# A change to a kernel

A Trainium2 kernel in raw Bass. Each change is traced through the code before it is run; then its result is given, and at the end why.

## The inputs

From the reference program:

~~~python
kernel_name = 'mk_seq_postln_d2_jaxref_r4_8d3733'
~~~

The reference program's inputs, by name, type and shape:

~~~text
L0_attn_x: float32 [16, 512, 256]
L0_attn_w_qkv: float32 [768, 256]
L0_attn_b_qkv: float32 [768]
L0_attn_w_out: float32 [256, 256]
L0_attn_b_out: float32 [256]
L0_ffn_gate_w: float32 [16, 256]
L0_ffn_w1: float32 [16, 256, 256]
L0_ffn_w2: float32 [16, 256, 256]
L0_ffn_shared_gu: float32 [512, 256]
L0_ffn_shared_down: float32 [256, 256]
L1_attn_Wq: float32 [256, 256]
L1_attn_bq: float32 [256]
L1_attn_Wk: float32 [256, 16]
L1_attn_bk: float32 [16]
L1_attn_Wv: float32 [256, 16]
L1_attn_bv: float32 [16]
L1_attn_Wo: float32 [256, 256]
L1_attn_bo: float32 [256]
L1_ffn_gate_w: float32 [8, 256]
L1_ffn_w_gate: float32 [8, 128, 256]
L1_ffn_w_up: float32 [8, 128, 256]
L1_ffn_w_down: float32 [8, 256, 128]
~~~

## The kernel

This version passes the check below. Parts that the changes do not touch are left out, as marked.

~~~python
from contextlib import ExitStack
import numpy as np
import concourse.bass as bass
from concourse import mybir
F32, F32R, BF16 = mybir.dt.float32, mybir.dt.float32r, mybir.dt.bfloat16
ALU, ACT, AX = mybir.AluOpType, mybir.ActivationFunctionType, mybir.AxisListType
P = 128
NB, S, D = 16, 512, 256
H, HD = 16, 16
TB = S // P
KC = D // P
HALF = HD // 2
GROUPS, GH = 4, 4
# ... lines 14 to 16 left out
LEAD = 7
SCALE = 1.0 / float(np.sqrt(HD))
LN_EPS, SUM_EPS = 1e-5, 1e-8
MASKED = -3.0e38
DMA = 16
def at(eng, sem, value):
    if not isinstance(value, int) or value > 0:
        eng.wait_ge(sem, value)
def at_most(value, most):
    return min(value, most) if isinstance(value, int) else value
def at_alone(eng, sem, value, passed):
    at(eng, sem, value)
    if not isinstance(value, int):
        eng.sem_inc(passed, 1)
class Chain:
    def __init__(self, eng, sem, per_two):
        self.eng, self.sem, self.n, self.per_two = eng, sem, 0, per_two
    def then(self, instruction, alone=None):
        self.n = self.n + 1
        instruction.then_inc(self.sem, 1)
        if alone:
            at_alone(self.eng, self.sem, self.n, alone)
# ... lines 39 to 44 left out
    before = chain.n if chain else 0
# ... lines 46 to 54 left out
def exists(b):
    return not isinstance(b, int) or 0 <= b < NB
# ... lines 57 to 62 left out
def load_split_weights(nc, sems, specs, stage, name):
# ... lines 64 to 66 left out
    half = stage.shape[1] // 2
    def staged(n, w):
        return stage[: w, (n % 2) * half:(n % 2) * half + size(n)]
    def size(n):
        return int(np.prod(specs[n][0].shape[1:]))
    with nc.Block() as block:
        @block.sync
        def _(sp):
            for n, (src, hi, lo) in enumerate(specs):
                at(sp, lo_done, n - 1)
                sp.dma_start(staged(n, src.shape[0]), src).then_inc(landed, DMA)
                sp.wait_ge(landed, DMA * (n + 1))
        @block.scalar
        def _(act):
            for n, (src, hi, lo) in enumerate(specs):
                act.wait_ge(landed, DMA * (n + 1))
                act.activation(hi, staged(n, src.shape[0]), ACT.Copy).then_inc(hi_done, 1)
        @block.vector
        def _(dve):
            for n, (src, hi, lo) in enumerate(specs):
                dve.wait_ge(hi_done, n + 1)
                dve.tensor_tensor(lo, staged(n, src.shape[0]), hi, ALU.subtract).then_inc(lo_done, 1)
def attention_layer(nc, sems, passed, name, causal, x_in, x_out, w_qkv, b_qkv, w_out, b_out, tables, ident_in):
    NQ = 4 if causal else 3
    NV = 2 if causal else 1
    NE = 3 if causal else 4
    PW = 1280 if causal else TB * S
    KVH = H if causal else 1
    parts = [(0, 0, 0, 0), (1, 0, 128, 1), (1, 384, 384, 3), (2, 0, 256, 2)] if causal else [
        (kb, 0, 0, kb) for kb in range(TB)]
    start_of = {kb: bank * S + col for bank, col, q0, kb in parts}
    width = {0: S, 1: S, 2: 256} if causal else {kb: S for kb in range(TB)}
    VC = D if causal else HD
    with ExitStack() as ctx:
        def sb(n, shape, dt=F32):
            return ctx.enter_context(nc.sbuf_tensor(f"{name}_{n}", shape, dt))
        def sem(n):
            return sems.enter_context(nc.semaphore(f"{name}_{n}"))
        q_dram = nc.dram_tensor(f"{name}_q_stacked", [NB, 2, HD, H, S], F32, kind="Internal").ap()
        k_dram = nc.dram_tensor(f"{name}_k_stacked", [NB, 2, HD, H, S], F32, kind="Internal").ap() if causal else None
        qs = sb("q_stack", [P, H, S], F32R)
        ks = sb("k_stack", [P, H if causal else 2, S], F32R)
        probs = sb("probs", [P, 2, GH, PW])
        vo = sb("v_ones", [P, 2, TB, KVH, 32])
        xn = sb("x_to_turn", [P, TB, D])
        xr = sb("x_residual", [P, TB, D])
        xt = [sb(f"xT_{p}", [P, KC, S], F32R) for p in ("hi", "lo")]
        qf = sb("q_projected", [P, 2, S])
        kf = sb("k_projected", [P, 2, S]) if causal else sb("k_projected", [HD, S])
        q_parts = sb("q_parts", [P, 2, 2, S], F32R)
        k_parts = sb("k_parts", [P, 2, 2, S], F32R) if causal else sb("k_parts", [HD, 2, S], F32R)
        mx = sb("row_max", [P, H * TB])
        mh = sb("max_parts", [GH * TB, 2, P], F32R)
        osb = sb("o_raw", [P, S])
        on = sb("o_normed", [P, TB, D])
        ot = [sb(f"oT_{p}", [P, KC, S], F32R) for p in ("hi", "lo")]
        den = sb("denominators", [P, 2, GH * TB])
        hb = sb("h", [P, 2, 2, D])
        stats = sb("stats", [P, 4, 6])
        mv = sb("mean_var", [P, 4, 2])
        veps = sb("var_eps", [P, 4])
        rstd = sb("rstd", [P, 4])
        mhalf = sb("minus_half", [P, 2])
        yo = sb("y_out", [P, TB, D])
        bo = sb("b_out", [P, D])
        ident = sb("identity", [P, P])
        QKC = 2 * D if causal else D + HD
        wqk = [sb(f"w_qk_{p}", [P, KC, QKC], F32R) for p in ("hi", "lo")]
        wv = [sb(f"w_v_{p}", [P, KC, VC], F32R) for p in ("hi", "lo")]
        wo = [sb(f"w_o_{p}", [P, KC, D], F32R) for p in ("hi", "lo")]
        bqk = sb("b_qk", [P, NQ])
        bv = sb("b_v", [P, VC])
        if causal:
            prods = sb("rope_products", [P, 4, S])
            rot = sb("rope_sums", [P, 2, S])
            cs = sb("cos_sin", [P, 2, S])
            mask = sb("causal_mask", [P, S], BF16)
            junk = sb("junk", [P, 2, S], BF16)
        def psum(n, banks):
            return ctx.enter_context(nc.psum_tensor(f"{name}_{n}", [P, banks, S], F32))
        m_ps = psum("ps_max", 2)
        e_ps = psum("ps_exp", NE)
        o_ps = psum("ps_o", 1)
        x0_ps = psum("ps_x0", 1)
        x1_ps = psum("ps_x1", 1) if causal else x0_ps
        const_landed, const_made = sem("const_landed"), sem("const_made")
        xn_landed, xr_landed, xr_biased = sem("xn_landed"), sem("xr_landed"), sem("xr_biased")
        q_written, k_written, max_landed = sem("q_written"), sem("k_written"), sem("max_landed")
        stack_landed = [sem(f"stack_landed_{g}") for g in range(GROUPS)]
        ks_landed, stored = sem("ks_landed"), sem("stored")
        m_scored, m_reduced, e_scored, e_exped, masked = (
            sem("m_scored"), sem("m_reduced"), sem("e_scored"), sem("e_exped"), sem("masked"))
        pv_done, o_evac, o_turned, o_normed = sem("pv_done"), sem("o_evac"), sem("o_turned"), sem("o_normed")
        mx_turned, mx_split = sem("mx_turned"), sem("mx_split")
        xt_turned, xt_hi, xt_split = sem("xt_turned"), sem("xt_hi"), sem("xt_split")
        qk_made, qk_evac, v_made, v_evac = sem("qk_made"), sem("qk_evac"), sem("v_made"), sem("v_evac")
        roped, summed = sem("roped"), sem("summed")
        q_hi, q_split, k_hi, k_split = sem("q_hi"), sem("q_split"), sem("k_hi"), sem("k_split")
        on_turned, on_hi, on_split = sem("on_turned"), sem("on_hi"), sem("on_split")
        y_made, y_evac, var_made, rstd_made, y_normed = (
            sem("y_made"), sem("y_evac"), sem("var_made"), sem("rstd_made"), sem("y_normed"))
        dve_order = sem("dve_order")
        dve_passed, pool_passed = passed
        stage = probs.rearrange("p a b c -> p (a b c)")[:, 0:4096]
        load_split_weights(nc, sems, [
            (w_qkv[0], *[w.rearrange("p c n -> p (c n)") for w in wqk]),
            (w_qkv[1], *[w.rearrange("p c n -> p (c n)") for w in wv]),
            (w_out, *[w.rearrange("p c n -> p (c n)") for w in wo]),
        ], stage, name)
        with nc.Block() as block:
            @block.sync
            def _(sp):
                loads = [(ident[:], ident_in), (bqk[:], b_qkv[0]), (bv[:], b_qkv[1]), (bo[:], b_out)]
                if causal:
                    loads += [(cs[:], tables[0])]
                for dst, src in loads:
                    sp.dma_start(dst, src).then_inc(const_landed, DMA)
                sp.wait_ge(const_landed, DMA * len(loads))
            @block.gpsimd
            def _(pool):
                pool.memset(mhalf[:], -0.5)
                pool.memset(vo[:], 0.0).then_inc(const_made, 1)
                pool.wait_ge(const_made, 1)
                pool.memset(vo[:, :, :, :, HD:HD + 1], 1.0)
                if causal:
                    pool.memset(mask[:], 0.0).then_inc(const_made, 1)
                    pool.wait_ge(const_made, 2)
                    pool.affine_select(out=mask[:], in_=mask[:], pattern=[[-1, S]], compare_op=ALU.is_ge,
                                       fill=MASKED, base=384, channel_multiplier=1)
            @block.vector
            def _(dve):
                dve.memset(ks[:].bitcast(F32), -1.0)
                dve.memset(qs[:].bitcast(F32), 0.0)
        def x_start(b, shared_bank):
            q = (qk_evac, at_most((b + 2) * NQ, NB * NQ))
            if isinstance(b, int) and b < 0:
                return q, q if shared_bank else (mx_split, 0)
            m = (mx_split, 1) if isinstance(b, int) and b == 0 else (o_normed, (b - 1) * GROUPS + 2)
            return (m, m) if shared_bank else (q, m)
        with nc.Block() as block:
            @block.tensor
            def _(pe):
                def body(b, par=None):
                    par = b % 2 if isinstance(b, int) else par
                    x0, x1 = x_start(b, not causal)
                    free = {"x0": x0, "x1": x1}
                    def bank(which, emptied):
                        k = which if causal else "x0"
                        at(pe, *free[k])
                        free[k] = emptied
                        return (x1_ps if which == "x1" else x0_ps)[:, 0, :]
# ... lines 218 to 235 stand in the diff
                            done = [p[0] for p in parts]
                            for i, (bk, col, q0, kb) in enumerate(parts):
                                n = (b * H + s) * NE + bk
                                if bk not in done[:i]:
                                    at(pe, e_exped, n - NE + 1)
                                kr = ks[:, s if causal else par, kb * P:(kb + 1) * P]
                                w = (S - q0) if causal else S
# ... lines 243 to 248 stand in the diff
                            pp = par if bp is b else 1 - par
                            if j == 0:
                                if causal:
                                    pe.wait_ge(masked, (bp * H) + gp * GH + GH)
                                else:
                                    pe.wait_ge(e_exped, (bp * H + gp * GH + GH) * NE)
                                pe.wait_ge(v_evac, (bp + 1) * NV)
                                at(pe, o_evac, G)
                            kb = j
                            q0 = kb * P if causal else 0
                            c0 = start_of[kb]
                            for hh in range(GH):
                                head = gp * GH + hh if causal else 0
                                mm = pe.matmul(o_ps[32 * hh:32 * hh + 32, 0, q0:S], vo[:, pp, kb, head, :],
                                               probs[:, gp % 2, hh, c0:c0 + S - q0], start=kb == 0, stop=kb == TB - 1)
                            if j == GH - 1:
                                mm.then_inc(pv_done, 1)
                        if s in (4, 6) and exists(b + 1) and (s - 4) // 2 < NV:
                            i = (s - 4) // 2
                            pe.wait_ge(xt_split, (b + 2) * KC)
                            ps = bank("x0", (v_evac, (b + 1) * NV + i + 1))
                            for t in range(TB // NV):
                                for c in range(KC):
                                    tok = slice((i * (TB // NV) + t) * P, (i * (TB // NV) + t + 1) * P)
                                    mm = product(pe, ps[:, t * VC:(t + 1) * VC], [x[:, c, tok] for x in xt],
                                                 [w[:, c, :] for w in wv], c == 0, c == KC - 1)
                            mm.then_inc(v_made, 1)
                        if s in (8, 9) and exists(b + 2):
                            c = s - 8
                            pe.wait_ge(xn_landed, (b + 3) * DMA)
                            ps = bank("x0", (xt_split, (b + 2) * KC + c + 1))
                            for t in range(TB):
                                mm = pe.transpose(ps[:, t * P:(t + 1) * P], xn[:, t, c * P:(c + 1) * P], ident[:])
                            mm.then_inc(xt_turned, 1)
                        if 10 <= s < 10 + NQ and exists(b + 2):
                            i = s - 10
                            pe.wait_ge(xt_split, (b + 3) * KC)
                            ps = bank("x0", (qk_evac, (b + 2) * NQ + i + 1))
                            n = P if causal or i < 2 else HD
                            for c in range(KC):
                                mm = product(pe, ps[0:n, :], [w[:, c, i * P:i * P + n] for w in wqk],
                                             [x[:, c, :] for x in xt], c == 0, c == KC - 1)
                            mm.then_inc(qk_made, 1)
                        if s % GH == 1:
                            bt, gt = (b, g + 1) if g + 1 < GROUPS else (b + 1, 0)
                            if exists(bt):
                                pe.wait_ge(m_reduced, (bt * H + gt * GH + GH) * TB)
                                ps = bank("x1", (mx_split, bt * GROUPS + gt + 1))
                                pe.transpose(ps[0:GH * TB, 0:P], mx[:, gt * GH * TB:(gt + 1) * GH * TB],
                                             ident[:]).then_inc(mx_turned, 1)
                        if s % GH == 2:
                            bt, gt = (b, g - 2) if g >= 2 else (b - 1, g + 2)
                            if exists(bt):
                                G = bt * GROUPS + gt
                                pe.wait_ge(o_evac, G + 1)
                                ps = bank("x1", (o_normed, G + 1))
                                for t in range(TB):
                                    mm = pe.transpose(ps[:, t * P:(t + 1) * P], osb[:, t * P:(t + 1) * P], ident[:])
                                mm.then_inc(o_turned, 1)
                        if s in (7, 8) and exists(b - 1):
                            c = s - 7
                            pe.wait_ge(o_normed, b * GROUPS)
                            ps = bank("x1", (on_split, (b - 1) * KC + c + 1))
                            for t in range(TB):
                                mm = pe.transpose(ps[:, t * P:(t + 1) * P], on[:, t, c * P:(c + 1) * P], ident[:])
                            mm.then_inc(on_turned, 1)
                        if s in (11, 12) and exists(b - 1):
                            i = s - 11
                            pe.wait_ge(on_split, b * KC)
                            ps = bank("x1", (y_evac, (b - 1) * 2 + i + 1))
                            for t in range(2):
                                for c in range(KC):
                                    tok = slice((2 * i + t) * P, (2 * i + t + 1) * P)
                                    mm = product(pe, ps[:, t * D:(t + 1) * D], [o[:, c, tok] for o in ot],
                                                 [w[:, c, :] for w in wo], c == 0, c == KC - 1)
                            mm.then_inc(y_made, 1)
                over_batches(pe, body, -2, (2, 14), NB)
            @block.scalar
            def _(act):
                def body(b, par=None):
                    for s in range(H):
                        g, j = divmod(s, GH)
                        if j == 0:
                            bt, gt = (b, g - 2) if g >= 2 else (b - 1, g + 2)
                            if exists(bt):
                                G = bt * GROUPS + gt
                                act.wait_ge(pv_done, G + 1)
                                at(act, o_turned, G)
                                act.activation(osb[:], o_ps[:, 0, :], ACT.Copy).then_inc(o_evac, 1)
                        if exists(b):
                            if j == 0:
                                at(act, pv_done, b * GROUPS + g - 1)
                            for c in range(NE):
                                act.wait_ge(e_scored, (b * H + s) * NE + c + 1)
                                act.activation(probs[:, g % 2, j, c * S:c * S + width[c]], e_ps[:, c, 0:width[c]],
                                               ACT.Exp, scale=SCALE).then_inc(e_exped, 1)
                        if s == 0 and exists(b + 1):
                            src = rot if causal else qf
                            if causal:
                                act.wait_ge(summed, (b + 1) * 2 + 1)
                            else:
                                act.wait_ge(qk_evac, (b + 1) * NQ + 2)
                            at(act, q_written, (b + 1) * DMA)
                            act.activation(q_parts[:, 0], src[:], ACT.Copy).then_inc(q_hi, 1)
                        if s == 2 and exists(b + 1):
                            if causal:
                                act.wait_ge(summed, (b + 1) * 2 + 2)
                                at(act, k_written, (b + 1) * DMA)
                                act.activation(k_parts[:, 0], rot[:], ACT.Copy).then_inc(k_hi, 1)
                            else:
                                act.wait_ge(qk_evac, (b + 2) * NQ)
                                at(act, ks_landed, (b + 1) * 3 * DMA)
                                act.activation(k_parts[:, 0], kf[:], ACT.Copy).then_inc(k_hi, 1)
                        if s in (8, 9) and exists(b + 2):
                            c = s - 8
                            act.wait_ge(xt_turned, (b + 2) * KC + c + 1)
                            at(act, v_made, (b + 2) * NV)
                            act.activation(xt[0][:, c, :], x0_ps[:, 0, :], ACT.Copy).then_inc(xt_hi, 1)
                        if s in (7, 8) and exists(b - 1):
                            c = s - 7
                            act.wait_ge(on_turned, (b - 1) * KC + c + 1)
                            at(act, y_made, (b - 1) * 2)
                            act.activation(ot[0][:, c, :], x1_ps[:, 0, :], ACT.Copy).then_inc(on_hi, 1)
                        if 10 <= s < 10 + NQ and exists(b + 2):
                            i = s - 10
                            act.wait_ge(qk_made, (b + 2) * NQ + i + 1)
                            if causal:
                                at(act, roped, ((b + 1) * 2 + i // 2 + 1) * 4)
                                dst, n = (qf, kf)[i // 2][:, i % 2, :], P
                            elif i < 2:
                                at(act, q_split, b + 2)
                                dst, n = qf[:, i, :], P
                            else:
                                at(act, k_split, b + 2)
                                dst, n = kf[:], HD
                            act.activation(dst, x0_ps[0:n, 0, :], ACT.Identity, bias=bqk[0:n, i:i + 1]).then_inc(qk_evac, 1)
                over_batches(act, body, -2, (2, 14), NB)
            @block.vector
            def _(dve):
                chain = Chain(dve, dve_order, 2 * (GROUPS * 3 + 2 * 3))
                def body(b, par=None):
                    par = b % 2 if isinstance(b, int) else par
                    def normalise(i):
                        dve.wait_ge(rstd_made, (b - 1) * 2 + i + 1)
                        at(dve, stored, (b - 1) * DMA)
                        for t in range(2):
                            n = 2 * i + t
# ... lines 396 to 420 stand in the diff
                            dve.wait_ge(v_made, (b + 1) * NV + i + 1)
                            src = x0_ps[:, 0, 0:n * VC].rearrange("p (t h d) -> p t h d", t=n, d=HD)
                            dst = vo[:, 1 - par, i * n:(i + 1) * n, :, 0:HD]
                            bias = spread(bv[:], [[0, n], [HD, KVH], [1, HD]])
                            dve.tensor_tensor(dst, src, bias, ALU.add).then_inc(v_evac, 1)
                        if s in (8, 9) and exists(b + 2):
                            c = s - 8
                            dve.wait_ge(xt_hi, (b + 2) * KC + c + 1)
                            dve.tensor_tensor(xt[1][:, c, :], x0_ps[:, 0, :], xt[0][:, c, :],
                                              ALU.subtract).then_inc(xt_split, 1)
                        if s % GH == 1:
                            bt, gt = (b, g + 1) if g + 1 < GROUPS else (b + 1, 0)
                            if exists(bt):
                                G = bt * GROUPS + gt
                                dve.wait_ge(mx_turned, G + 1)
                                at(dve, max_landed, G * 2 * DMA)
                                mt = x1_ps[0:GH * TB, 0, 0:P]
                                chain.then(dve.tensor_copy(mh[:, 0, :], mt))
                                dve.tensor_tensor(mh[:, 1, :], mt, mh[:, 0, :], ALU.subtract).then_inc(mx_split, 1)
                        if s % GH == 2:
                            bt, gt = (b, g - 2) if g >= 2 else (b - 1, g + 2)
                            if exists(bt):
                                dve.wait_ge(o_turned, bt * GROUPS + gt + 1)
                                o4 = x1_ps[:, 0, :].rearrange("p (t h e) -> p t h e", t=TB, h=GH)
                                sums = o4[:, :, :, HD:HD + 1].rearrange("p t h e -> p t (h e)")
                                d4 = den[:, 0, :].rearrange("p (t h) -> p t h", t=TB)
                                chain.then(dve.tensor_scalar(d4, sums, SUM_EPS if causal else 0.0, None, ALU.add))
                                chain.then(dve.reciprocal(den[:, 1, :], den[:, 0, :]))
                                r = spread(den[:, 1, :], [[GH, TB], [1, GH], [0, HD]])
                                o = on[:, :, gt * GH * HD:(gt + 1) * GH * HD].rearrange("p t (h d) -> p t h d", d=HD)
                                dve.tensor_tensor(o, o4[:, :, :, 0:HD], r, ALU.mult).then_inc(o_normed, 1)
                        if s == 1 and exists(b + 1):
# ... lines 453 to 455 left out
                            if causal:
                                dve.wait_ge(q_split, b + 2)
                                dve.wait_ge(roped, ((b + 1) * 2 + 2) * 4)
                                dve.tensor_tensor(rot[:, 0, :], prods[:, 0, :], prods[:, 1, :], ALU.subtract)
                                dve.tensor_tensor(rot[:, 1, :], prods[:, 2, :], prods[:, 3, :], ALU.add).then_inc(summed, 1)
                        if s == 3 and exists(b + 1):
                            dve.wait_ge(k_hi, b + 2)
                            kp = k_parts
                            dve.tensor_tensor(kp[:, 1], (rot if causal else kf)[:], kp[:, 0],
                                              ALU.subtract).then_inc(k_split, 1)
                        if s == 14 and causal and exists(b + 2):
                            dve.wait_ge(roped, ((b + 2) * 2 + 1) * 4)
                            at(dve, k_split, b + 2)
                            dve.tensor_tensor(rot[:, 0, :], prods[:, 0, :], prods[:, 1, :], ALU.subtract)
                            dve.tensor_tensor(rot[:, 1, :], prods[:, 2, :], prods[:, 3, :], ALU.add).then_inc(summed, 1)
                        if s in (7, 8) and exists(b - 1):
                            c = s - 7
                            dve.wait_ge(on_hi, (b - 1) * KC + c + 1)
                            dve.tensor_tensor(ot[1][:, c, :], x1_ps[:, 0, :], ot[0][:, c, :],
                                              ALU.subtract).then_inc(on_split, 1)
                        if s in (11, 12) and exists(b - 1):
                            i = s - 11
                            dve.wait_ge(y_made, (b - 1) * 2 + i + 1)
                            dve.wait_ge(xr_biased, b)
                            src = x1_ps[:, 0, :].rearrange("p (t d) -> p t d", t=2)
                            dve.tensor_tensor(hb[:, i], src, xr[:, 2 * i:2 * i + 2, :], ALU.add).then_inc(y_evac, 1)
                            dve.wait_ge(y_evac, (b - 1) * 2 + i + 1)
                            dve.bn_stats(stats[:, 2 * i, :], hb[:, i, 0, :])
                            chain.then(dve.bn_stats(stats[:, 2 * i + 1, :], hb[:, i, 1, :]), dve_passed)
                            dve.bn_aggr(mv[:, 2 * i, :], stats[:, 2 * i, :])
                            chain.then(dve.bn_aggr(mv[:, 2 * i + 1, :], stats[:, 2 * i + 1, :]))
                            dve.tensor_scalar(veps[:, 2 * i:2 * i + 2],
                                              mv[:, 2 * i:2 * i + 2, 1:2].rearrange("p t e -> p (t e)"),
# ... lines 489 to 494 stand in the diff
            def _(pool):
                def body(b, par=None):
                    for s in range(H):
                        g, j = divmod(s, GH)
                        if causal and exists(b):
                            at_alone(pool, e_exped, (b * H + s + 1) * NE, pool_passed)
                            for kbs, step in (((0, 1, 2), 512), ((3,), 0)):
                                starts = sorted(start_of[kb] for kb in range(TB))
                                first = 896 if len(kbs) == 1 else 0
                                dims = [[512, 3], [1, P]] if first == 0 else [[1, P]]
                                blk = spread(probs[:, g % 2, j, first:first + 1], dims)
                                pattern = [[0, 3], [1, P]] if first == 0 else [[1, P]]
                                ins = pool.affine_select(out=blk, in_=blk, pattern=pattern, compare_op=ALU.is_ge,
                                                         fill=0.0, base=0, channel_multiplier=-1)
                            ins.then_inc(masked, 1)
                        if causal:
                            for slot, which, ahead, part in ((12, 0, 2, 0), (13, 0, 2, 1), (15, 1, 2, 0), (0, 1, 1, 1)):
                                bt = b + ahead
                                if s == slot and exists(bt):
                                    src = (qf, kf)[which]
                                    if part == 0:
                                        pool.wait_ge(qk_evac, bt * NQ + 2 * which + 2)
                                        at(pool, summed, bt * 2 + which)
                                    for e in range(2):
                                        pool.tensor_tensor(prods[:, 2 * part + e, :], src[:, e, :],
                                                           cs[:, (e + part) % 2, :], ALU.mult).then_inc(roped, 1)
                        if s == 8 and exists(b - 1):
                            pool.wait_ge(xr_landed, b * DMA)
                            pool.tensor_tensor(xr[:], xr[:], spread(bo[:], [[0, TB], [1, D]]), ALU.add).then_inc(xr_biased, 1)
# ... lines 524 to 528 left out
                over_batches(pool, body, -2, (2, 14), NB)
            @block.sync
            def _(sp):
                def rows(x, b):
                    return x[bass.ds(b, 1)].rearrange("o (t p) d -> p (o t) d", p=P)
                def body(b, par=None):
                    par = b % 2 if isinstance(b, int) else par
                    for s in range(H):
                        g = s // GH
                        if s % GH == 1:
                            bt, gt = (b, g + 1) if g + 1 < GROUPS else (b + 1, 0)
                            if exists(bt):
                                sp.wait_ge(mx_split, bt * GROUPS + gt + 1)
                                for r in range(2):
                                    sp.dma_start(qs[MAX_ROW + r:MAX_ROW + r + 1, gt * GH:(gt + 1) * GH, :].bitcast(F32),
# ... lines 544 to 548 left out
                        if s == 4 and exists(b + 1):
# ... lines 550 to 554 left out
                            else:
                                at(sp, e_scored, b * H * NE)
# ... lines 557 to 560 left out
                        if s in (4, 7, 11, 15) and exists(b + 1):
                            gt = (4, 7, 11, 15).index(s)
                            at(sp, e_scored, (b * H + gt * GH + GH) * NE)
                            hs = slice(gt * GH, (gt + 1) * GH)
                            for n, (rq, rk) in enumerate(((0, 0), (0, 1), (1, 0))):
                                for dram, stack, r in ((q_dram, qs, rq), (k_dram, ks, rk))[:2 if causal else 1]:
# ... lines 567 to 569 left out
                        if s == 4 and exists(b + 2):
                            at(sp, xt_turned, (b + 2) * KC)
                            sp.dma_start(xn[:], rows(x_in, b + 2)).then_inc(xn_landed, DMA)
                        if s == 5 and exists(b - 1):
                            at(sp, y_evac, (b - 1) * 2)
# ... lines 575 to 578 left out
                over_batches(sp, body, -2, (2, 14), NB)
                sp.wait_ge(stored, NB * DMA)
def expert_layer(nc, sems, passed, name, x_in, x_out, gate, up_w, down_w, E, TOP, plain, glu, ident_in):
# ... lines 582 to 587 left out
    with ExitStack() as ctx:
# ... lines 589 to 596 left out
        xt = [sb(f"xT_{p}", [P, KC, S], F32R) for p in ("hi", "lo")]
        hf = sb("h", [P, 2 * S])
        ht = [sb(f"hT_{p}", [P, 2, 2 * S], F32R) for p in ("hi", "lo")]
# ... lines 600 to 616 left out
        def psum(n, banks):
            return ctx.enter_context(nc.psum_tensor(f"{name}_{n}", [P, banks, S], F32))
        h_ps = [psum("ps_h0", 2), psum("ps_h1", 2)]
        y_ps = psum("ps_y", 2)
        t_ps = psum("ps_turn", 2)
# ... lines 622 to 631 left out
        dve_passed, pool_passed = passed
# ... lines 633 to 640 left out
        with nc.Block() as block:
# ... lines 642 to 646 left out
            def _(pool):
                pool.memset(mhalf[:], -0.5)
                pool.memset(lg[:], MASKED)
            @block.vector
            def _(dve):
                dve.memset(top[:], MASKED)
        def unit(b, u):
            return b * U + u
        with nc.Block() as block:
            @block.tensor
            def _(pe):
                def turn(b, n, src):
                    at(pe, xt_split, b * turns + n - 1)
                    for t in range(TB):
                        mm = pe.transpose(t_ps[:, n % 2, t * P:(t + 1) * P], src[:, t, (n % KC) * P:(n % KC + 1) * P],
                                          ident[:])
                    mm.then_inc(x_turned, 1)
                def route(b):
                    pe.wait_ge(xt_split, b * turns + KC)
                    for t in range(TB):
                        for c in range(KC):
                            mm = product(pe, t_ps[:, 0, t * E:(t + 1) * E], [x[:, c, t * P:(t + 1) * P] for x in xt],
                                         [w[:, c, :] for w in wg], c == 0, c == KC - 1)
                    mm.then_inc(routed, 1)
                def prepare(b):
                    pe.wait_ge(x_landed, (b + 1) * DMA)
                    at(pe, logits_read, b)
# ... lines 674 to 682 left out
                def up(b, u):
# ... lines 684 to 686 left out
                    at(pe, h_split, n - 1)
                    for m in range(2):
                        for c in range(KC):
                            mm = product(pe, h_ps[u % 2][:, m, :], [w[:, u, c, m * P:(m + 1) * P] for w in w1],
                                         [x[:, c, :] for x in xt], c == 0, c == KC - 1)
                    mm.then_inc(h_made, 1)
                def down(b, u):
                    n = unit(b, u)
                    pe.wait_ge(h_split, n + 1)
                    for i in range(2):
                        at(pe, y_added, 2 * n + i - 1)
                        for t in range(2):
                            tok = (2 * i + t) * P
                            for c in range(DC[u]):
                                mm = product(pe, y_ps[:, i, t * D:(t + 1) * D],
                                             [h[:, u % 2, c * S + tok:c * S + tok + P] for h in ht],
                                             [w[:, d_first[u] + c, :] for w in w2], c == 0, c == DC[u] - 1)
                        mm.then_inc(y_made, 1)
# ... lines 705 to 716 left out
                over_batches(pe, body, -1, (2, 14), NB)
            @block.scalar
            def _(act):
                def prepare(b):
                    for n in range(turns):
                        act.wait_ge(x_turned, b * turns + n + 1)
                        if n == 0:
                            at(act, h_made, unit(b, 0))
# ... lines 725 to 731 left out
                def hidden(b, u):
                    n = unit(b, u)
                    act.wait_ge(h_made, n + 1)
                    w = 2 * S if kinds[u] == "plain" else S
                    at(act, h_split, n)
# ... lines 737 to 742 left out
                    at(act, y_made, 2 * (n - 1))
# ... lines 744 to 752 left out
                over_batches(act, body, -1, (2, 14), NB)
            @block.vector
            def _(dve):
# ... lines 756 to 760 left out
                def prepare(b, par):
# ... lines 762 to 767 left out
                    at_alone(dve, logits_read, b + 1, dve_passed)
# ... lines 769 to 771 left out
                    chain.then(dve.tensor_copy(top[:, :, 0:TOP], top8[:, :, 0:TOP]), dve_passed)
# ... lines 773 to 775 left out
                    if TOP > 1:
# ... lines 777 to 781 left out
                        chain.then(dve.tensor_reduce(tot[:, 0, :], wt, AX.X, ALU.add))
# ... lines 783 to 785 left out
                    else:
# ... lines 787 to 789 left out
                        chain.then(dve.tensor_scalar(tot[:, 0, :], ex[:, :, 0:1].rearrange("p t e -> p (t e)"),
                                                     1.0, None, ALU.add))
# ... lines 792 to 797 left out
                def hidden(b, u):
                    n = unit(b, u)
                    w = 2 * S if kinds[u] == "plain" else S
                    if kinds[u] == "glu":
                        dve.wait_ge(h_silu, n + 1)
                        dve.tensor_tensor(hf[:, 0:S], hf[:, 0:S], h_ps[u % 2][:, 1, :], ALU.mult).then_inc(h_whole, 1)
# ... lines 804 to 806 left out
                def add_up(b, u, par):
# ... lines 808 to 812 left out
                    for i in range(2):
                        dve.wait_ge(y_made, 2 * n + i + 1)
                        for t in range(2):
                            k = 2 * i + t
                            weight = wt2[:, par, k, u:u + 1] if u < E else 1.0
                            ins = dve.scalar_tensor_tensor(out=acc[:, k, :], in0=y_ps[:, i, t * D:(t + 1) * D],
                                                           scalar=weight, in1=(acc if u else xn)[:, k, :],
                                                           op0=ALU.mult, op1=ALU.add)
                        ins.then_inc(y_added, 1)
                def moments(b):
# ... lines 823 to 825 left out
                    chain.then(ins, dve_passed)
# ... lines 827 to 829 left out
                    dve.tensor_scalar(veps[:], mv[:, :, 1:2].rearrange("p t e -> p (t e)"), LN_EPS, None,
                                      ALU.add).then_inc(var_made, 1)
                def normalise(b):
                    dve.wait_ge(rstd_made, b + 1)
                    at(dve, stored, b * DMA)
# ... lines 835 to 839 left out
                def body(b, par=None):
                    par = b % 2 if isinstance(b, int) else par
# ... lines 842 to 860 left out
                over_batches(dve, body, -1, (2, 14), NB, chain)
            @block.gpsimd
            def _(pool):
# ... lines 864 to 867 left out
                over_batches(pool, body, -1, (2, 14), NB)
            @block.sync
            def _(sp):
                def rows(x, b):
                    return x[bass.ds(b, 1)].rearrange("o (t p) d -> p (o t) d", p=P)
                def body(b, par=None):
                    if exists(b + 1):
                        at(sp, y_added, unit(b, 0) * 2 + 2)
# ... lines 876 to 879 left out
                over_batches(sp, body, -1, (2, 14), NB)
                sp.wait_ge(stored, NB * DMA)
def phase(nc, sems, passed, which, x, out, a):
    if which == "a0":
        attention_layer(nc, sems, passed, "l0", True, x, out, (a["l0_wqk"], a["l0_wv"]), (a["l0_bqk"], a["l0_bv"]),
                        a["l0_wo"], a["l0_bo"], (a["cos_sin"],), a["ident"])
    if which == "e0":
        expert_layer(nc, sems, passed, "e0", x, out, a["e0_gate"], a["e0_up"], a["e0_down"], 16, 4, 16, 2, a["ident"])
    if which == "a1":
        attention_layer(nc, sems, passed, "l1", False, x, out, (a["l1_wqk"], a["l1_wv"]), (a["l1_bqk"], a["l1_bv"]),
                        a["l1_wo"], a["l1_bo"], (), a["ident"])
    if which == "e1":
        expert_layer(nc, sems, passed, "e1", x, out, a["e1_gate"], a["e1_up"], a["e1_down"], 8, 1, 0, 8, a["ident"])
def program(nc, x, out, a):
    between = [nc.dram_tensor(n, [NB, S, D], F32, kind="Internal").ap() for n in ("x1", "x2", "x3")]
    stops = [x, *between, out]
    with ExitStack() as sems:
        passed = [sems.enter_context(nc.semaphore(n)) for n in ("dve_passed", "pool_passed")]
        for n, which in enumerate(("a0", "e0", "a1", "e1")):
            phase(nc, sems, passed, which, stops[n], stops[n + 1], a)
def layouts(i):
# ... lines 901 to 905 left out
    order = np.arange(D).reshape(H, HALF, 2).transpose(2, 1, 0).reshape(-1)
# ... lines 907 to 931 left out
    a["e1_up"] = np.stack([chunks(np.concatenate([g.T, u.T], 1)) for g, u in zip(f["L1_ffn_w_gate"], f["L1_ffn_w_up"])])
    a["e1_down"] = np.ascontiguousarray(f["L1_ffn_w_down"].transpose(2, 0, 1))
    inv = (10000.0 ** (-np.arange(0, HD, 2, dtype=np.float32) / HD)).astype(np.float32)
    ang = np.arange(S, dtype=np.float32)[None, :] * inv[:, None]
    a["cos_sin"] = np.repeat(np.stack([np.cos(ang), np.sin(ang)], 1), H, 0).astype(np.float32)
    a["ident"] = np.eye(P, dtype=np.float32)
    return a
def kernel(**inputs):
# ... lines 940 to 944 left out
    out = nc.dram_tensor("out", [NB, S, D], F32, kind="ExternalOutput").ap()
# ... lines 946 to 948 left out
~~~

## The check

Each version is built for the chip and then run in the instruction-level simulator with its race detector on. The run must end, and the outputs must be finite and agree with the reference within bounds. A version can fail by a data race, a semaphore race, a deadlock, NaN or inf, wrong values, a read of memory that it has not written, or a refusal by the build. The simulator fills memory that was never written with NaN and refuses most reads of bytes that still belong to an earlier tile.

## Change 1, to the kernel above

~~~diff
--- before.py
+++ after.py
@@ -218,18 +218,21 @@
                     for s in range(H):
                         g, j = divmod(s, GH)
                         bm, hm = (b, s + LEAD) if s + LEAD < H else (b + 1, s + LEAD - H)
-                        if exists(bm):
-                            if hm % GH == 0:
+                        def row_scores(*blocks):
+                            if not exists(bm):
+                                return
+                            if hm % GH == 0 and blocks[0] == 0:
                                 pe.wait_ge(stack_landed[hm // GH], (bm + 1) * (6 if causal else 3) * DMA)
                                 if not causal and hm == 0:
                                     pe.wait_ge(ks_landed, (bm + 1) * 3 * DMA)
-                            for qb in range(TB):
+                            for qb in blocks:
                                 n = (bm * H + hm) * TB + qb
                                 at(pe, m_reduced, n - 1)
                                 w = (qb + 1) * P if causal else S
                                 kr = ks[0:MAX_ROW, hm, 0:w] if causal else ks[0:MAX_ROW, par if bm is b else 1 - par, :]
                                 pe.matmul(m_ps[:, qb % 2, 0:w], qs[0:MAX_ROW, hm, qb * P:(qb + 1) * P], kr,
                                           start=True, stop=True).then_inc(m_scored, 1)
+                        row_scores(0, 1)
                         if exists(b):
                             if j == 0:
                                 pe.wait_ge(max_landed, (b * GROUPS + g + 1) * 2 * DMA)
@@ -243,6 +246,11 @@
                                 mm = pe.matmul(e_ps[:, bk, col:col + w], kr, qs[:, s, q0:S], start=True, stop=True)
                                 if bk not in done[i + 1:]:
                                     mm.then_inc(e_scored, 1)
+                                if i == 1:
+                                    row_scores(2)
+                        else:
+                            row_scores(2)
+                        row_scores(3)
                         bp, gp = (b, g - 1) if g else (b - 1, GROUPS - 1)
                         if exists(bp):
                             G = bp * GROUPS + gp
@@ -396,25 +404,8 @@
                             ins = dve.tensor_scalar(yo[:, n, :], hb[:, i, t, :], mv[:, n, 0:1], rstd[:, n:n + 1],
                                                     ALU.subtract, ALU.mult)
                         ins.then_inc(y_normed, 1)
-                    for s in range(H):
+                    def other_work(s):
                         g, j = divmod(s, GH)
-                        bm, hm = (b, s + LEAD) if s + LEAD < H else (b + 1, s + LEAD - H)
-                        if exists(bm):
-                            for qb in range(TB):
-                                n = (bm * H + hm) * TB + qb
-                                if causal:
-                                    at(dve, m_reduced, n - 1)
-                                    at_alone(dve, m_scored, n + 1, dve_passed)
-                                else:
-                                    dve.wait_ge(m_scored, n + 1)
-                                w = (qb + 1) * P
-                                col = mx[:, hm * TB + qb:hm * TB + qb + 1]
-                                if causal:
-                                    dve.tensor_tensor_reduce(junk[:, qb % 2, 0:w], m_ps[:, qb % 2, 0:w],
-                                                             mask[:, 512 - w:512], 1.0, MASKED,
-                                                             ALU.add, ALU.max, col).then_inc(m_reduced, 1)
-                                else:
-                                    dve.tensor_reduce(col, m_ps[:, qb % 2, :], AX.X, ALU.max).then_inc(m_reduced, 1)
                         if s in (4, 6) and exists(b + 1) and (s - 4) // 2 < NV:
                             i = (s - 4) // 2
                             n = TB // NV
@@ -489,6 +480,26 @@
                                               LN_EPS, None, ALU.add).then_inc(var_made, 1)
                         if s in (12, 13) and exists(b - 1):
                             normalise(s - 12)
+                    for s in range(H):
+                        bm, hm = (b, s + LEAD) if s + LEAD < H else (b + 1, s + LEAD - H)
+                        for qb in range(TB):
+                            if qb == 2 and s:
+                                other_work(s - 1)
+                            if exists(bm):
+                                n = (bm * H + hm) * TB + qb
+                                if causal:
+                                    at(dve, m_reduced, n - 1)
+                                    at_alone(dve, m_scored, n + 1, dve_passed)
+                                else:
+                                    dve.wait_ge(m_scored, n + 1)
+                                w = (qb + 1) * P
+                                col = mx[:, hm * TB + qb:hm * TB + qb + 1]
+                                if causal:
+                                    dve.tensor_tensor_reduce(junk[:, qb % 2, 0:w], m_ps[:, qb % 2, 0:w],
+                                                             mask[:, 512 - w:512], 1.0, MASKED,
+                                                             ALU.add, ALU.max, col).then_inc(m_reduced, 1)
+                                else:
+                                    dve.tensor_reduce(col, m_ps[:, qb % 2, :], AX.X, ALU.max).then_inc(m_reduced, 1)
                 chain.per_two = 2 * (GROUPS * 3 + 2 * 2)
                 over_batches(dve, body, -2, (2, 14), NB, chain)
             @block.gpsimd
~~~

### Trace

1. Hunks in order.
   - Hunk 1 (tensor engine): the row-score loop becomes `row_scores(*blocks)`, called as `row_scores(0, 1)` before the exp scores. It touches `m_ps` banks 0 and 1, `m_scored`, `m_reduced`, `stack_landed` and `ks_landed`.
   - Hunk 2 (tensor engine): `row_scores(2)` goes after the second part (`i == 1`), or into the `else` when b does not exist. `row_scores(3)` follows.
   - Hunk 3 (vector engine): the row-max loop leaves the top of the s loop, and the rest of that body becomes `other_work(s)`.
   - Hunk 4 (vector engine): a new s loop reduces blocks 0 and 1, calls `other_work(s - 1)` when `qb == 2 and s`, then reduces blocks 2 and 3. So `other_work` runs one step late. Operands and increments are unchanged.

2. Names and counts. `other_work` recomputes `g, j`, and takes `b`, `par`, `normalise` and `chain` from the enclosing body. `parts` has four entries in both layers, so `i == 1` is met once per s. When b and bm exist, blocks 0, 1, 2, 3 are each issued once, in order; the `else` covers b = -2, b = -1 and b = 16. The stack wait is guarded by `blocks[0] == 0`, so it precedes the first read of each head group.

3. Is any work dropped, given that `other_work(15)` is never called? The printed guards are s in (4, 6), (8, 9), `s % GH == 1`, `s % GH == 2`, 1, 3, 14, (7, 8), (11, 12) and (12, 13). None holds at 15, and `other_work(14)` runs at s = 15. Nothing printed is lost.

4. `m_ps` handshake. For step k of scores, n = 4k + qb.
   - Block 2 waits `m_reduced >= 4k+1` and block 3 waits `4k+2`. Both come from reduces 0 and 1, which precede `other_work`.
   - Block 0 of the next step waits `4k+3`, which is reduce 2, after `other_work(s-1)`.
   - So the tensor engine cannot start step s+1 until the vector engine has done `other_work(s-1)`. That work needs tensor-engine results of step s-1, which come earlier.
   
   Bank reuse stays ordered by `at(pe, m_reduced, n - 1)`.

5. Now the reverse direction. The vector engine reaches `other_work(s)` only in its step s+1, after two reduces that wait `m_scored` for blocks 0 and 1 of the tensor engine's step s+1. So does the tensor engine, inside step s, ever wait for something that `other_work(s)` of the same step increments? If so, each side waits for the other. The candidates are the `bank(...)` waits where one PSUM bank is used twice in one step.

6. Causal layer, where x0 and x1 are separate banks.
   - x0 uses: v at 4 and 6, xt at 8 and 9, qk at 10 to 13. That is one per step.
   - x1 uses: max transposes at 1, 5, 9, 13; o transposes at 2, 6, 10, 14; on at 7 and 8; y at 11 and 12. Again one per step.
   - Example at s = 9: the x1 bank waits `on_split` from `other_work(8)`, which the vector engine runs in its step 9 after blocks 0 and 1, and the tensor engine has already issued those.
   - At s = 10, `pe.wait_ge(xt_split, (b + 3) * KC)` needs `other_work(9)`, run in vector step 10 before block 2. This is met too.
   
   No same-step wait appears in layer l0.

7. Causal layer, other engines. `mx_split` of s = 1 now comes in vector step 2. The sync queue stores the max rows then, and the tensor engine needs `max_landed` at s = 4. `k_split` of s = 3 comes in vector step 4, and the tensor engine wants the stack at step 9 (hm = 0). The Pool's `summed` wait at slot 15 for which = 1 is met by `other_work(1)` of that batch, in step 2. These lags fit. The `rot` and `prods` order is still held by `roped`, `summed`, `q_split` and `k_split`. Lines 550 to 569 are partly left out and are not guessed at.

8. Non-causal layer l1. Here `x1_ps = ... else x0_ps`, and `bank` does `k = which if causal else "x0"`. Every turn and projection shares one bank and one `free["x0"]`. Step s = 9 has two uses:
   - `if s in (8, 9) and exists(b + 2)`: c = 1 sets `free["x0"]` to `(xt_split, (b + 2) * KC + 2)`.
   - `if s % GH == 1`: bt, gt = (b, 3), and `bank("x1", ...)` performs `at(pe, xt_split, (b + 2) * KC + 2)`.

9. Run b = 0, s = 9 by hand, with KC = 2.
   - The tensor engine issues four row-score blocks for hm = 9 + 7 - 16 = 0 of batch 1, then exp scores and its PV share. It then transposes xn for batch 2 and increments `xt_turned` to 6.
   - For the max transpose it waits `m_reduced >= (0 + 12 + 4) * 4 = 64`, which is head 15, reduced in step 8. Then it waits `xt_split >= 6`.
   - `xt_split` reaches 6 only through `dve.tensor_tensor(xt[1][:, c, :], ...)` at s = 9, c = 1, inside `other_work(9)`.
   - The vector engine calls `other_work(9)` at its s = 10, qb = 2. Before that come the reduces of qb 0 and 1 for hm = 1 of batch 1, with `dve.wait_ge(m_scored, n + 1)` and n = (16 + 1) * 4 = 68.
   - `m_scored` >= 69 needs the tensor engine's `row_scores(0, 1)` of step 10. After step 9 the count stands at 68.

10. Is there an escape? The scalar engine only provides `xt_hi`, the input to the split; it does not increment `xt_split`. The tensor engine's wait sits ahead of step 10 in its own stream, and the vector engine's reduce wait sits ahead of `other_work(9)` in its stream. The skill's overview says that each engine has its own instruction stream and synchronizes only through semaphores, so nothing jumps either wait. The cycle is: tensor step 9 waits `xt_split` 6, vector step 10 waits `m_scored` 69. In the earlier order `other_work(9)` followed the four reduces of step 9, all scored at the top of tensor step 9, so the wait could be met.

11. Could b = -2 or -1 stop earlier? At b = -1, s = 9, bt = -1 does not exist, so there is no second use in that step. At s = 13, bt = (0, 0) waits `qk_evac`, from the scalar engine. At s = 8 the second use (`s in (7, 8)`) needs `exists(b - 1)`, false until b = 1, where the same cycle would recur. So b = 0, s = 9 of l1 is the first stop.

12. Weighing. The handshake on `m_ps`, the operands and the causal layer hold on the printed lines, with no unordered access found before l1. The l1 cycle does not depend on timing, since the counts 6 and 69 are fixed by program order. The forecast is a hang in the non-causal attention layer at batch 0, step 9.

Verdict before the run: it deadlocks (chance of passing: 4 in 100).

### Result

The version deadlocked.

~~~text
DeadlockException: Deadlock detected!
simulate(): machine quiescent with 49 timeline(s) still parked — deadlock:
  core 0 I-16612: parked on SemWait { wait: SyncWait { sync_type: semaphore, id: 206, ant_name: Some("l1_xt_split"), wait_mode: sem_ge_imm, wait_value: Some(6), wait_reg: None }, receive_overhead_ns: 29 }
  core 0 I-19855: parked on SemWait { wait: SyncWait { sync_type: semaphore, id: 195, ant_name: Some("l1_e_scored"), wait_mode: sem_ge_imm, wait_value: Some(41), wait_reg: None }, receive_overhead_ns: 8 }
~~~

## Trying a fix

Steps 8 to 10 found this: `l1_xt_split` parked at 6 is the shared-bank wait of tensor step 9, and `l1_e_scored` at 41 is the scalar engine awaiting step 10's first exp scores. The non-causal layer needs `other_work(s)` within step s; the causal lag can stay.

~~~diff
--- before.py
+++ after.py
@@ -484,5 +484,5 @@
                         bm, hm = (b, s + LEAD) if s + LEAD < H else (b + 1, s + LEAD - H)
                         for qb in range(TB):
-                            if qb == 2 and s:
+                            if causal and qb == 2 and s:
                                 other_work(s - 1)
                             if exists(bm):
@@ -501,4 +501,6 @@
                                 else:
                                     dve.tensor_reduce(col, m_ps[:, qb % 2, :], AX.X, ALU.max).then_inc(m_reduced, 1)
+                        if not causal:
+                            other_work(s)
                 chain.per_two = 2 * (GROUPS * 3 + 2 * 2)
                 over_batches(dve, body, -2, (2, 14), NB, chain)
~~~

In layer l1, `other_work(9)` now needs only the four scores of step 9, which the tensor engine issues before its second use of the bank, so `xt_split` can reach 6; steps 6, 7, 8 and others with two uses close likewise. Tensor interleaving stays in both layers, and the causal lag stays. The risk is a fault in l1 or e1 that the deadlock hid, or a race in left-out lines; no printed count changes, so this weighs little. Chance of passing: 90 in 100.

The patched version passed the check.

The run confirms that l1 and the whole program end and pass; the patched version was not run on a chip. It cures the cycle, and gives up the one-step lag in l1, whose vector engine again reduces all four blocks first. Whether `other_work(s)` could sit before block 2 of its own step was not tested.

"needs only the four scores" is false: the split also waits `xt_hi`, and `other_work(9)` goes on to wait `mx_turned`, which the tensor engine raises after its second use of the bank; the split stands before that wait. "steps 6, 7" is false: in l1 steps 8 to 12 use the bank twice.

## Why change 1 failed

A stream cannot pass its own wait, so vector work that the tensor engine waits for within step s must not stand behind a wait for scores that the tensor engine issues only in step s + 1. The rule follows from the two streams in the code. Before the change, the split of a step stood behind no reduce later than those of the same step. A chip would hang too (not run): the Trainium skill's hang-debugging page lists unsatisfiable semaphore waits as a cause.

The trace in hindsight. Steps 8 to 10 decided it, and their 6, 64, 68 and 69 recount correctly. Step 7 is false where it says the slot-15 wait "is met by `other_work(1)` of that batch, in step 2": with which = 1 the wait is `summed` >= 2(b + 2) + 1, while the s = 1 sums bring only 2(b + 2). The missing increment is the s = 14 work, run as `other_work(14)` in vector step 15. No cycle follows from that. Step 9 also puts all four row-score blocks before the exp scores; in the code block 2 follows the second exp score and block 3 the last, which changes none of the counts. The exp wait in the message settles that the stop is in tensor step 9, not at the step-10 `xt_split` wait, which has the same value. Step 7 left lines 550 to 569 open. The recurrence at b = 1 in step 11 is not run; the patched version passes there.

To carry over. When work on one engine is delayed behind waits for another engine's next step, check every wait on that work that the other engine meets before it issues what the delayed stream waits for. A PSUM bank used twice within one step makes such a wait when its first use is emptied by the delayed work, so each layer variant that aliases banks needs its own check.
